# A change to a kernel

A Trainium2 kernel in raw Bass. Each change is traced through the code before it is run; then its result is given, and at the end why.

## The inputs

From the reference program:

~~~python
kernel_name = 'mk_seq_preln_d2_jaxref_r4_0a4b6d'
~~~

The reference program's inputs, by name, type and shape:

~~~text
L0_attn_x: float32 [16, 512, 256]
L0_attn_w_qkv: float32 [256, 3072]
L0_attn_w_out: float32 [1024, 256]
L0_attn_ln_g: float32 [256]
L0_attn_ln_b: float32 [256]
L0_attn_mem_beta: float32 [1, 16, 1, 1]
L0_ffn_gate_w: float32 [8, 256]
L0_ffn_correction_bias: float32 [8]
L0_ffn_Wg: float32 [8, 256, 128]
L0_ffn_Wu: float32 [8, 256, 128]
L0_ffn_Wd: float32 [8, 128, 256]
L0_ffn_Wg_s: float32 [256, 128]
L0_ffn_Wu_s: float32 [256, 128]
L0_ffn_Wd_s: float32 [128, 256]
L1_attn_ln1_g: float32 [256]
L1_attn_ln1_b: float32 [256]
L1_attn_WQ: float32 [256, 256]
L1_attn_bQ: float32 [256]
L1_attn_WK: float32 [256, 256]
L1_attn_bK: float32 [256]
L1_attn_WV: float32 [256, 256]
L1_attn_bV: float32 [256]
L1_attn_WO: float32 [256, 256]
L1_attn_bO: float32 [256]
L1_attn_Wg: float32 [256, 256]
L1_attn_bg: float32 [256]
L1_attn_A: float32 [64]
L1_attn_Bw: float32 [256, 64]
L1_attn_Cw: float32 [64, 256]
L1_attn_ln2_g: float32 [256]
L1_attn_ln2_b: float32 [256]
L1_attn_W1: float32 [256, 1024]
L1_attn_b1: float32 [1024]
L1_attn_W2: float32 [1024, 256]
L1_attn_b2: float32 [256]
L1_ffn_gate_w: float32 [8, 256]
L1_ffn_w_gate: float32 [8, 128, 256]
L1_ffn_w_up: float32 [8, 128, 256]
L1_ffn_w_down: float32 [8, 256, 128]
~~~

## The kernel

This version passes the check below. Parts that the changes do not touch are left out, as marked.

~~~python
import itertools
from contextlib import ExitStack
import concourse.bass as bass
from concourse import mybir
F32 = mybir.dt.float32
F32R = mybir.dt.float32r
BF16 = mybir.dt.bfloat16
I32 = mybir.dt.int32
ALU = mybir.AluOpType
ACT = mybir.ActivationFunctionType
AX = mybir.AxisListType
P = 128
D = 256
DC = D // P
SEQ = 512
T = SEQ // P
NSEQ = 16
EPS = 1e-5
class Order:
    def __init__(self, eng, sem):
        self.eng, self.sem, self.n, self.base, self.per = eng, sem, 0, 0, 0
    def link(self, ins):
        ins.then_inc(self.sem, 1)
        self.n += 1
        self.eng.wait_ge(self.sem, self.base + self.n)
    def step(self, it):
        if isinstance(it, int) and it == 0:
            self.start = self.n
        elif not self.per:
            self.per = self.n
        if self.per:
            self.base = self.start + it * self.per
        else:
            self.base = self.start
        self.n = 0
# ... lines 36 to 51 left out
def moe_phase(nc, name, src, dst, wg_d, wu_d, wd_d, gate_d, bias_d, lower_d, half_d, ident_d, shared):
    E = wg_d.shape[1]
    E0 = 1 if shared else 0
    NE = E - E0
# ... lines 56 to 61 left out
    with ExitStack() as ctx:
        def sb(nm, shape, dt=F32):
            return ctx.enter_context(nc.sbuf_tensor(f"{name}_{nm}", shape, dt))
        def ps(nm, shape):
            return ctx.enter_context(nc.psum_tensor(f"{name}_{nm}", shape, F32))
        def sem(nm):
            return ctx.enter_context(nc.semaphore(f"{name}_{nm}"))
# ... lines 69 to 77 left out
        half = sb("half", [P, T])
        eps = sb("eps", [P, T])
        ident = sb("ident", [P, P])
        x_in = sb("x_in", [P, 2, T, D])
# ... lines 82 to 86 left out
        stats = sb("stats", [P, T, 6])
        mv = sb("mv", [P, T, 2])
        var = sb("var", [P, T])
        rstd = sb("rstd", [P, T])
        carrier = sb("carrier", [P, 1])
# ... lines 92 to 104 left out
        cw = sb("cw", [P, 2, T, NE])
# ... lines 106 to 109 left out
        loaded = sem("loaded")
        split = sem("split")
        x_loaded = sem("x_loaded")
        var_ready = sem("var_ready")
        rstd_ready = sem("rstd_ready")
# ... lines 115 to 131 left out
        dve_order = sem("dve_order")
        pool_order = sem("pool_order")
# ... lines 134 to 136 left out
        block = ctx.enter_context(nc.Block())
        @block.sync
        def _(sp):
            sp.dma_start(x_in[:, 0], src_v[0]).then_inc(x_loaded, 16)
            sp.dma_start(wgu_raw[:, 0, :], wg_d.rearrange("p e c i -> p (e c i)")).then_inc(loaded, 16)
            sp.dma_start(wgu_raw[:, 1, :], wu_d.rearrange("p e c i -> p (e c i)")).then_inc(loaded, 16)
            sp.dma_start(wd_raw[:], wd_d.rearrange("p e d -> p (e d)")).then_inc(loaded, 16)
            sp.dma_start(gate[:], gate_d).then_inc(loaded, 16)
            sp.dma_start(lower[:], lower_d).then_inc(loaded, 16)
            sp.dma_start(half[:], half_d).then_inc(loaded, 16)
            sp.dma_start(ident[:], ident_d).then_inc(loaded, 16)
            if shared:
                sp.dma_start(bias[:], bias_d).then_inc(loaded, 16)
            def body(it, par):
                if not last_step(it):
                    sp.wait_ge(var_ready, it + 1)
                    if not first_step(it):
                        sp.wait_ge(acc_done, (it - 1) * T * E + T)
                    sp.dma_start(x_in[:, 1 - par], sequence(src_v, it + 1)).then_inc(x_loaded, 16)
                sp.wait_ge(acc_done, (it + 1) * T * E)
                sp.dma_start(sequence(dst_v, it), acc[:]).then_inc(stored, 16)
            steps(sp, body)
            sp.wait_ge(stored, 16 * NSEQ)
        @block.gpsimd
        def _(pool):
            order = Order(pool, pool_order)
            pool.wait_ge(loaded, 16 * LOADS)
            order.link(nc.gpsimd.memset(eps[:], EPS))
            def body(it, par):
                order.step(it)
                pool.wait_ge(var_ready, it + 1)
                order.link(nc.gpsimd.tensor_tensor(var[:], mv[:, :, 1], eps[:], ALU.add))
                nc.gpsimd.tensor_tensor(rstd[:], var[:], half[:], ALU.pow).then_inc(rstd_ready, 1)
            steps(pool, body)
        @block.scalar
        def _(act):
# ... lines 173 to 232 left out
        def _(dve):
            order = Order(dve, dve_order)
            link = order.link
            nc.vector.memset(carrier[:], 0.0)
            def stats_of(it, par):
                dve.wait_ge(x_loaded, (it + 1) * 16)
# ... lines 239 to 244 left out
                last.then_inc(var_ready, 1)
            def normalise(it, par):
                dve.wait_ge(rstd_ready, it + 1)
# ... lines 248 to 252 left out
            def ranks(a, n):
                for t in range(T):
                    me = a[:, t, 0:n].unsqueeze(2).to_broadcast([P, n, n])
                    other = a[:, t, 0:n].unsqueeze(1).to_broadcast([P, n, n])
# ... lines 257 to 276 left out
            def weights_top4(it, par):
# ... lines 278 to 281 left out
                nc.vector.scalar_tensor_tensor(cw[:, par], cw[:, par], 2.5, total[:].unsqueeze(2).to_broadcast([P, T, NE]), ALU.mult, ALU.mult).then_inc(routed, 1)
# ... lines 283 to 294 left out
            def lo_sub(it, par):
                dve.wait_ge(hi_ready, it + 1)
                nc.vector.tensor_tensor(xT_lo[:, par], xT[:], xT_hi[:, par].bitcast(F32), ALU.subtract).then_inc(lo_ready, 1)
# ... lines 298 to 304 left out
            def h_lo_sub(it, par, e):
# ... lines 306 to 309 left out
                nc.vector.tensor_tensor(h_lo[:, k, :], h_sb[:, k, :], h_hi[:, k, :].bitcast(F32), ALU.subtract).then_inc(hlo_ready, 1)
            def accumulate(it, par, e):
                for t in range(T):
# ... lines 313 to 321 left out
                    else:
                        nc.vector.scalar_tensor_tensor(acc[:, t, :], y_ps[:, t, :], cw[:, par, t, e - E0:e - E0 + 1], into, ALU.mult, ALU.add).then_inc(acc_done, 1)
# ... lines 324 to 327 left out
            nc.vector.tensor_tensor(wd_lo[:].rearrange("p e d -> p (e d)"), wd_raw[:], wd_hi[:].bitcast(F32).rearrange("p e d -> p (e d)"), ALU.subtract).then_inc(split, 1)
# ... lines 329 to 373 left out
        def _(pe):
# ... lines 375 to 413 left out
            pe.wait_ge(loaded, 16 * LOADS)
# ... lines 415 to 438 left out
SEG = 32
SEGS = SEQ // SEG
PAIRS = HEADS // 2
# ... lines 442 to 453 left out
    def __init__(self, sem, count, at=lambda i: True, step=1):
        self.sem, self.step, self.seen = sem, step, {}
# ... lines 456 to 463 left out
def attn0_phase(nc, x, out, wqk_d, wv_d, wo_d, lng_d, lnb_d, beta_heads_d, cos_d, sin_d, window_d, half_d, ident_d):
    NB = NSEQ // BSEQ
    N = NB * GROUPS * SEGS
    NR = NB * QUADS
    FIRST = -12
    sems = []
    with ExitStack() as ctx:
        def sb(nm, shape, dt=F32, c=ctx):
            return c.enter_context(nc.sbuf_tensor(f"a_{nm}", shape, dt))
        def ps(nm, shape):
            return ctx.enter_context(nc.psum_tensor(f"a_{nm}", shape, F32))
        def sem(nm):
            sems.append(nc.alloc_semaphore(f"a_{nm}"))
            return sems[-1]
# ... lines 478 to 480 left out
        wqk = [sb(f"wqk_{h}", [P, 2, PAIRS, DC, P], F32R) for h in ("hi", "lo")]
        wv = [sb(f"wv_{h}", [P, DC, HEADS * DH], F32R) for h in ("hi", "lo")]
        wo = [sb(f"wo_{h}", [P, PAIRS, D], F32R) for h in ("hi", "lo")]
        loaded = sem("loaded")
        hi_split = sem("hi_split")
        lo_split = sem("lo_split")
        with ExitStack() as c1:
# ... lines 488 to 490 left out
            block = c1.enter_context(nc.Block())
# ... lines 492 to 494 left out
            def _(sp):
                sp.dma_start(wqk_raw[:], wqk_d).then_inc(loaded, 16)
                sp.dma_start(wv_raw[:], wv_d).then_inc(loaded, 16)
                sp.dma_start(wo_raw[:], wo_d).then_inc(loaded, 16)
            @block.scalar
            def _(act):
                act.wait_ge(loaded, 48)
                for hi, lo, raw in flat:
                    nc.scalar.copy(hi, raw).then_inc(hi_split, 1)
            @block.vector
            def _(dve):
                dve.wait_ge(loaded, 48)
                for n, (hi, lo, raw) in enumerate(flat):
                    dve.wait_ge(hi_split, n + 1)
                    nc.vector.tensor_tensor(lo, raw, hi.bitcast(F32), ALU.subtract).then_inc(lo_split, 1)
# ... lines 510 to 515 left out
        window = sb("window", [P, SEG])
        maskb = sb("maskb", [P, T, SEG], BF16)
        identb = sb("identb", [P, P], BF16)
        ident = sb("ident", [P, P])
        half = sb("half", [P, T])
        eps = sb("eps", [P, T])
        carrier = sb("carrier", [P, 1])
# ... lines 523 to 526 left out
        stats = sb("stats", [P, T, DC, 6])
        mv = sb("mv", [P, T, 2])
        lnt = sb("lnt", [P, 4, T])
        rstd = sb("rstd", [P, T])
        shift = sb("shift", [P, T])
        xT_hl = [sb(f"xT_{h}", [P, QUADS, DC, SEQ], F32R) for h in ("hi", "lo")]
        acc = sb("acc", [P, QUADS, T, D])
        raw = sb("raw", [P, 3, 2, SEQ])
# ... lines 535 to 551 left out
        o_hl = [sb(f"o_{h}", [P, PU, P], F32R) for h in ("hi", "lo")]
# ... lines 553 to 577 left out
        const_in = sem("const_in")
# ... lines 579 to 581 left out
        var_ready = Signal(sem("var_ready"), NR)
        rstd_ready = Signal(sem("rstd_ready"), NR)
# ... lines 584 to 626 left out
        dve_order = sem("dve_order")
        pool_order = sem("pool_order")
        CONSTS = 8
# ... lines 630 to 634 left out
        block = ctx.enter_context(nc.Block())
        @block.sync
        def _(sp):
            for dst, src in ((lng, lng_d), (lnb, lnb_d), (beta, beta_heads_d), (cos, cos_d), (sin, sin_d), (window, window_d), (half, half_d), (ident, ident_d)):
                sp.dma_start(dst[:], src).then_inc(const_in, 16)
# ... lines 640 to 653 left out
            def swaps(m):
                if not 0 <= m < N:
                    return
                for a, (raw_ready, rope_ready, swapped) in enumerate(((rawq_ready, qrope_ready, qswapped), (rawk_ready, krope_ready, kswapped))):
                    raw_ready.wait(sp, m)
                    rope_ready.wait(sp, m - 1)
                    for h in range(2):
                        for e in range(2):
                            to, fr = 64 * h + 32 * e, 64 * h + 32 * (1 - e)
                            sp.dma_start(swap[to:to + 32, a], raw[fr:fr + 32, m % 3, a]).then_inc(swapped.sem, 16)
# ... lines 664 to 674 left out
        def _(pool):
            order = Order(pool, pool_order)
            link = order.link
            pool.wait_ge(const_in, 16 * CONSTS)
            link(nc.gpsimd.memset(eps[:], EPS))
            def inverse_deviations(r):
                var_ready.wait(pool, r)
                link(nc.gpsimd.tensor_tensor(lnt[:, 0], mv[:, :, 1], eps[:], ALU.add))
                link(nc.gpsimd.tensor_tensor(lnt[:, 1], lnt[:, 0], half[:], ALU.pow))
                link(nc.gpsimd.tensor_tensor(lnt[:, 2], lnt[:, 1], lnt[:, 1], ALU.mult))
                link(nc.gpsimd.tensor_tensor(lnt[:, 0], lnt[:, 2], mv[:, :, 1], ALU.mult))
                link(nc.gpsimd.tensor_tensor(lnt[:, 2], lnt[:, 0], eps[:], ALU.add))
                link(nc.gpsimd.tensor_tensor(lnt[:, 3], lnt[:, 2], half[:], ALU.pow))
                nc.gpsimd.tensor_scalar(lnt[:, 0], mv[:, :, 0], -1.0, None, ALU.mult)
                link(nc.gpsimd.tensor_tensor(rstd[:], lnt[:, 1], lnt[:, 3], ALU.mult))
                rstd_ready.by(nc.gpsimd.tensor_tensor(shift[:], lnt[:, 0], rstd[:], ALU.mult))
            def rotate(m):
                if not 0 <= m < N:
                    return
                segments = lambda ap: ap.rearrange("p (w i) -> p w i", i=SEG)
                table = lambda a: a[:].unsqueeze(1).to_broadcast([P, SEQ // SEG, SEG])
                q, k = (segments(raw[:, m % 3, a]) for a in range(2))
                q_sw, k_sw = (segments(swap[:, a]) for a in range(2))
                qswapped.wait(pool, m)
                nc.gpsimd.tensor_tensor(q_sw, q_sw, table(sin), ALU.mult)
                s_ready.wait(pool, m)
                link(nc.gpsimd.tensor_tensor(q, q, table(cos), ALU.mult))
                qrope_ready.by(nc.gpsimd.tensor_tensor(q, q, q_sw, ALU.add))
                kswapped.wait(pool, m)
                nc.gpsimd.tensor_tensor(k_sw, k_sw, table(sin), ALU.mult)
                link(nc.gpsimd.tensor_tensor(k, k, table(cos), ALU.mult))
                krope_ready.by(nc.gpsimd.tensor_tensor(k, k, k_sw, ALU.add))
            for n in STEPS:
                rotate(n + 4)
                if n - 2 in bases:
                    inverse_deviations(bases[n - 2])
        @block.scalar
        def _(act):
            act.wait_ge(const_in, 16 * CONSTS)
# ... lines 714 to 752 left out
            def normalise(r):
                rstd_ready.wait(act, r)
# ... lines 755 to 776 left out
        def _(dve):
            order = Order(dve, dve_order)
# ... lines 779 to 784 left out
            dve.wait_ge(const_in, 16 * CONSTS)
            nc.vector.tensor_copy(identb[:], ident[:])
            nc.vector.tensor_copy(maskb[:], window[:].unsqueeze(1).to_broadcast([P, T, SEG])).then_inc(setup, 1)
            dve.wait_ge(setup, 2)
            link(nc.vector.tensor_scalar(keep[:], beta[:], -1.0, 1.0, ALU.mult, ALU.add))
            def norm(r):
                xln_in.wait(dve, r)
                for t in range(T):
                    for c in range(DC):
                        ins = nc.vector.bn_stats(stats[:, t, c], x_ln[:, c, t])
                link(ins)
                nc.vector.memset(carrier[:], 0.0)
                for t in range(T):
                    ins = nc.vector.bn_aggr(mv[:, t], stats[:, t].rearrange("p c s -> p (c s)"))
                var_ready.by(ins)
# ... lines 800 to 861 left out
            def softmax_sum(n):
                if 0 <= n < N:
# ... lines 864 to 867 left out
                    nc.vector.tensor_tensor(ssum[:], ssum[:], keep[:, g * HU:(g + 1) * HU], ALU.mult).then_inc(dve_order, 1)
                    order.n += 1
            def softmax_end(n):
                if 0 <= n < N:
                    dve.wait_ge(dve_order, order.n)
# ... lines 873 to 910 left out
        def _(pe):
            pe.wait_ge(const_in, 16 * CONSTS)
            pe.wait_ge(setup, 2)
            pe.wait_ge(lo_split, 3)
# ... lines 915 to 1059 left out
            def project_out(n):
# ... lines 1061 to 1068 left out
                for j in range(PU):
                    ins = three(nc, bank_a[:, 0:D], [h[:, j] for h in o_hl], [w[:, g * PU + j] for w in wo], j == 0, j == PU - 1)
# ... lines 1071 to 1092 left out
KB = 2 * P
STATE = 64
DFF = 4 * D
MF = DFF // P
LAG_T, LAG_P = 3, 5
ROWS = 32
OC = H1 * ROWS // P
def attn1_phase(nc, x, out, wqk_d, wvg_d, bw_d, cw_d, wo_d, w1_d, w2_d, spread_d, cols_d, rows_d, b1_d, a_d, window_d, half_d, ident_d):
    x_v = x.rearrange("(n t p) d -> n p t d", t=T, p=P)
    out_v = out.rearrange("(n t p) d -> n p t d", t=T, p=P)
    with ExitStack() as ctx:
        def sb(nm, shape, dt=F32, c=ctx):
            return c.enter_context(nc.sbuf_tensor(f"c_{nm}", shape, dt))
        def ps(nm, shape):
            return ctx.enter_context(nc.psum_tensor(f"c_{nm}", shape, F32))
        def sem(nm):
            return ctx.enter_context(nc.semaphore(f"c_{nm}"))
        def halves(nm, shape):
            return [sb(f"{nm}_{h}", shape, F32R) for h in ("hi", "lo")]
        wqk = halves("wqk", [P, DC, 2 * D])
        wvg = halves("wvg", [P, DC, 2 * D])
        bw = halves("bw", [P, DC, P])
        cw = halves("cw", [P, D])
        wo = halves("wo", [P, OC, D])
# ... lines 1117 to 1148 stand in the diff
        a = sb("a", [P, 1])
# ... lines 1150 to 1167 stand in the diff
        q4 = sb("q4", [P, PAIRS1, SEQ], F32R)
        k4 = sb("k4", [P, PAIRS1, 2, SEQ], F32R)
        v = sb("v", [P, T, H1, ROWS])
        gate = sb("gate", [P, T, D])
        state = sb("state", [P, SEQ])
        state_hl = sb("state_hl", [P, SEQ], F32R)
        nmax = sb("nmax", [P, 4, 2])
        prob = sb("prob", [P, 4, 2, KB])
# ... lines 1176 to 1191 left out
        ff = sb("ff", [P, 2, SEQ])
        hn = ff[:].rearrange("p a (b d) -> p (a b) d", d=D)
        ff_hl = hT_hl
        s_ps = ps("s_ps", [P, 2, 2, KB])
# ... lines 1196 to 1199 left out
        oT = [bank.rearrange("p (g q) -> p g q", q=P) for bank in (o_ps[:], ab_ps[:, 0]) * 2]
        y_ps = s_ps[:].rearrange("p s h k -> p (s h) k")
        s_bank = [s_ps[:, k].rearrange("p h k -> p (h k)") for k in range(2)]
        in_ps = [ab_ps[:, 1], ab_ps[:, 0], s_bank[0], s_bank[1]]
        in_order = ((0, 1), (0, 0), (1, 1), (1, 0))
# ... lines 1205 to 1215 stand in the diff
        hhi_ready = sem("hhi_ready")
        hlo_ready = sem("hlo_ready")
        q_in_psum = sem("q_in_psum")
        zeroed = sem("zeroed")
        qhi_ready = sem("qhi_ready")
# ... lines 1221 to 1255 left out
        h2lo_ready = sem("h2lo_ready")
        ff_in_psum = sem("ff_in_psum")
        ff_ready = sem("ff_ready")
        ffhi_ready = sem("ffhi_ready")
        fflo_ready = sem("fflo_ready")
# ... lines 1261 to 1269 stand in the diff
                body(it)
        def keys_of(i):
            return slice(0 if i else P, KB)
        def head_of(j, h):
            return 2 * j + h
        def place(it, j):
            return (it * PAIRS1 + j) % STAGES, (it * PAIRS1 + j) // STAGES
        def blocks_of(i):
# ... lines 1278 to 1286 stand in the diff
                sp.dma_start(x_in[:], sequence(x_v, it)).then_inc(x_loaded, 16)
            def move_keys(it, j):
                r, use = place(it, j)
                sp.wait_ge(k4_ready, it * PAIRS1 + j + 1)
                for h in range(2):
                    rows_ = slice(h * P // 2, (h + 1) * P // 2)
                    sp.dma_start(k4[rows_, j, h].bitcast(F32), stage[r][rows_].bitcast(F32)).then_inc(k4_moved[r], 16)
            for j in range(HELD):
                move_keys(0, j)
            def body(it):
                for j in range(HELD, PAIRS1):
                    move_keys(it, j)
                if not last_step(it):
                    load(it + 1)
                    for j in range(HELD):
                        move_keys(it + 1, j)
                sp.wait_ge(result_ready, (it + 1) * T)
                sp.dma_start(sequence(out_v, it), res[:]).then_inc(stored, 16)
            bodies(sp, body)
            sp.wait_ge(stored, 16 * NSEQ)
        @block.gpsimd
        def _(pool):
# ... lines 1309 to 1315 stand in the diff
                order.link(nc.gpsimd.tensor_tensor(lnt[:, 1], lnt[:, 0], half[:], ALU.pow))
                order.link(nc.gpsimd.tensor_tensor(lnt[:, 2], lnt[:, 1], lnt[:, 1], ALU.mult))
                order.link(nc.gpsimd.tensor_tensor(lnt[:, 0], lnt[:, 2], mv[:, :, 1], ALU.mult))
                order.link(nc.gpsimd.tensor_tensor(lnt[:, 2], lnt[:, 0], eps[:], ALU.add))
                order.link(nc.gpsimd.tensor_tensor(lnt[:, 3], lnt[:, 2], half[:], ALU.pow))
                nc.gpsimd.tensor_tensor(lnt[:, 4], lnt[:, 1], lnt[:, 3], ALU.mult).then_inc(rstd_ready, 1)
            def inverse_deviation2(it):
                pool.wait_ge(var2_ready, it + 1)
                order.link(nc.gpsimd.tensor_tensor(lnt2[:, 0], mv2[:, :, 1], eps[:], ALU.add))
                nc.gpsimd.tensor_tensor(lnt2[:, 1], lnt2[:, 0], half[:], ALU.pow).then_inc(rstd2_ready, 1)
            def residuals(it):
                after(pool, h2T_in_psum, it * DC)
                for t in range(T):
                    last = nc.gpsimd.tensor_tensor(xb[:, t], x_in[:, t], rows[:, 2], ALU.add)
                for t in range(T):
                    last = nc.gpsimd.tensor_scalar(y[:, t], x_in[:, t], mv[:, t, 0:1], lnt[:, 1, t:t + 1], ALU.subtract, ALU.mult)
                last.then_inc(xb_ready, 1)
            def normalise(it, n):
# ... lines 1334 to 1336 left out
                nc.gpsimd.tensor_tensor(p, p, inv[:, n % 4].unsqueeze(2).to_broadcast([P, 2, KB])[:, :, keys_of(i)], ALU.mult).then_inc(norm_ready, 1)
            def mix_difference(it, t):
                pool.wait_ge(mix_copied, it * T + t + 1)
                link(nc.gpsimd.tensor_tensor(t1[:], mixed[:, 1], mixed[:, 0], ALU.subtract))
# ... lines 1341 to 1349 left out
                    after(pool, h2T_in_psum, it * DC)
                nc.gpsimd.tensor_tensor(x1[:, t], t1[:], y[:, t], ALU.add).then_inc(x1_done, 1)
            def mix_residual(it, t):
                pool.wait_ge(x1_done, it * T + t + 1)
                if t == 0:
# ... lines 1355 to 1361 stand in the diff
                for n in range(NS):
                    normalise(it, n)
                    if n in range(18, 23) or n in range(26, 31):
                        mix[(n - 18) % 8](it, (n - 18) // 8)
                    if n == 16 and not last_step(it):
                        inverse_deviations(it + 1)
# ... lines 1368 to 1374 left out
        @block.scalar
        def _(act):
            act.wait_ge(const_in, 16 * CONSTS)
            act.wait_ge(const_ready, 1)
            def h_hi(it, c):
                act.wait_ge(hT_ready, it * DC + c + 1)
                after(act, in_in_psum, it)
                nc.scalar.copy(hT_hl[0][:, c], hT[:, c]).then_inc(hhi_ready, 1)
            def qk_hi(it, a, m):
                act.wait_ge(q_in_psum, (it * 2 + a) * DC + 2 - m)
                after(act, k4_in_psum, it * PAIRS1)
                nc.scalar.activation(qk_hl[a][0][:, m], in_ps[in_order.index((a, m))], ACT.Identity, bias=(bq, bk)[a][:, m:m + 1]).then_inc(qhi_ready, 1)
            def q4_copy(it, j):
                act.wait_ge(q4_in_psum, it * PAIRS1 + j + 1)
                after(act, s_ready, it * NS)
                nc.scalar.copy(q4[:, j], q4_ps[j]).then_inc(q4_ready, 1)
# ... lines 1391 to 1393 left out
            def state_hi(it):
                act.wait_ge(state_ready, it + 1)
                after(act, mix_in_psum, it * T)
                nc.scalar.copy(state_hl[:], state[:]).then_inc(statehi_ready, 1)
# ... lines 1398 to 1406 left out
            def pT_copy(it, n):
# ... lines 1408 to 1412 left out
                nc.scalar.copy(pT[:, n % 2, :, b[0]:2], t_ps[:, n % 2, :, b[0]:2]).then_inc(pT_ready, 1)
            def mix_copy(it, t):
                act.wait_ge(mix_in_psum, it * T + t + 1)
                after(act, x1_done, it * T + t)
                nc.scalar.copy(mixed[:], c_ps[:]).then_inc(mix_copied, 1)
            def ao_hi(it, t):
# ... lines 1419 to 1424 left out
                nc.scalar.copy(aoT_hl[0][:], oT[t]).then_inc(aohi_ready, 1)
            def h2_hi(it, c):
                act.wait_ge(h2T_ready, it * DC + c + 1)
                after(act, ff_in_psum, it * MF)
                nc.scalar.copy(h2T_hl[0][:, c], h2T[:, c]).then_inc(h2hi_ready, 1)
            def gelu(it, m):
# ... lines 1431 to 1434 left out
                nc.scalar.activation(ff[:, m % 2], ab_ps[:, m % 2], ACT.Gelu, bias=b1[:, m:m + 1]).then_inc(ff_ready, 1)
            def ff_hi(it, m):
                act.wait_ge(ff_ready, it * MF + m + 1)
                after(act, y_in_psum, it * MF + m - 1)
                nc.scalar.copy(ff_hl[0][:, m % 2], ff[:, m % 2]).then_inc(ffhi_ready, 1)
# ... lines 1440 to 1450 left out
            def body(it):
# ... lines 1452 to 1473 left out
                nc.scalar.activation(table[:], b1[:, 0:1], ACT.Gelu)
# ... lines 1475 to 1486 left out
                if not last_step(it):
                    q4_copy(it + 1, 2)
                    nc.scalar.activation(table[:], b1[:, 0:1], ACT.Exp)
            bodies(act, body)
        @block.vector
        def _(dve):
            order = Order(dve, dve_order)
            link = order.link
            nc.vector.memset(v[:, :, 1:H1, DH1:ROWS], 0.0)
            nc.vector.memset(v[:, :, 0, DH1 + 1:ROWS], 0.0)
            nc.vector.memset(v[:, :, 0, DH1:DH1 + 1], 1.0)
            nc.vector.memset(ff[:].rearrange("p a b -> p (a b)"), 0.0).then_inc(zeroed, 1)
# ... lines 1499 to 1505 stand in the diff
            def norm(it):
                dve.wait_ge(x_loaded, 16 * (it + 1))
                after(dve, xb_ready, it)
                for t in range(T):
                    last = nc.vector.bn_stats(stats[:, t], x_in[:, t])
                link(last)
                nc.vector.memset(carrier[:], 0.0)
                for t in range(T):
                    last = nc.vector.bn_aggr(mv[:, t], stats[:, t])
                last.then_inc(var_ready, 1)
            def hn_of(it):
                dve.wait_ge(rstd_ready, it + 1)
                after(dve, hT_in_psum, it * DC)
                for t in range(T):
                    last = nc.vector.tensor_scalar(hn[:, t], x_in[:, t], mv[:, t, 0:1], lnt[:, 4, t:t + 1], ALU.subtract, ALU.mult)
                last.then_inc(hn_ready, 1)
            def affine(it, c, src, dst, g, b, waits, done):
                dve.wait_ge(waits, it * DC + c + 1)
                nc.vector.tensor_scalar(dst[:, c], src, g[:, c:c + 1], b[:, c:c + 1], ALU.mult, ALU.add).then_inc(done, 1)
            def h_affine(it, c):
                affine(it, c, ab_ps[:, 1], hT, ln1_g, ln1_b, hT_in_psum, hT_ready)
            def h_lo(it, c):
                dve.wait_ge(hhi_ready, it * DC + c + 1)
                nc.vector.tensor_tensor(hT_hl[1][:, c], hT[:, c], hT_hl[0][:, c].bitcast(F32), ALU.subtract).then_inc(hlo_ready, 1)
            def qk_lo(it, a, m):
                dve.wait_ge(qhi_ready, (it * 2 + a) * DC + 2 - m)
                nc.vector.scalar_tensor_tensor(qk_hl[a][1][:, m], in_ps[in_order.index((a, m))], (bq, bk)[a][:, m:m + 1], qk_hl[a][0][:, m].bitcast(F32), ALU.add, ALU.subtract).then_inc(qlo_ready, 1)
            def values_gates(it, t):
# ... lines 1534 to 1537 left out
                nc.vector.tensor_tensor(v[:, t, :, 0:DH1], heads(in_ps[t][:, 0:D]), heads(rows[:, 0]), ALU.add)
                nc.vector.tensor_tensor(gate[:, t], in_ps[t][:, D:2 * D], rows[:, 1], ALU.add).then_inc(vg_ready, 1)
# ... lines 1540 to 1551 left out
            def state_lo(it):
                dve.wait_ge(statehi_ready, it + 1)
                up = slice(STATE, P)
                nc.vector.tensor_tensor(state_hl[up], state[up], state_hl[up].bitcast(F32), ALU.subtract).then_inc(statelo_ready, 1)
# ... lines 1556 to 1565 left out
            def ao_lo(it, t):
                dve.wait_ge(aohi_ready, it * T + t + 1)
                nc.vector.tensor_tensor(aoT_hl[1][:], oT[t], aoT_hl[0][:].bitcast(F32), ALU.subtract).then_inc(aolo_ready, 1)
            def stats2_of(it, t):
                dve.wait_ge(x1_done, it * T + t + 1)
                last = nc.vector.bn_stats(stats2[:, t], x1[:, t])
# ... lines 1572 to 1576 left out
            def norm2(it):
                nc.vector.memset(carrier[:], 0.0)
                for t in range(T):
                    last = nc.vector.bn_aggr(mv2[:, t], stats2[:, t])
                last.then_inc(var2_ready, 1)
            def h2n_of(it):
                dve.wait_ge(rstd2_ready, it + 1)
                dve.wait_ge(res_ready, (it + 1) * T)
                for t in range(T):
                    last = nc.vector.tensor_scalar(x1[:, t], x1[:, t], mv2[:, t, 0:1], lnt2[:, 1, t:t + 1], ALU.subtract, ALU.mult)
                last.then_inc(h2n_ready, 1)
            def h2_lo(it, c):
                dve.wait_ge(h2hi_ready, it * DC + c + 1)
                nc.vector.tensor_tensor(h2T_hl[1][:, c], h2T[:, c], h2T_hl[0][:, c].bitcast(F32), ALU.subtract).then_inc(h2lo_ready, 1)
            def ff_lo(it, m):
                dve.wait_ge(ffhi_ready, it * MF + m + 1)
                nc.vector.tensor_tensor(ff_hl[1][:, m % 2], ff[:, m % 2], ff_hl[0][:, m % 2].bitcast(F32), ALU.subtract).then_inc(fflo_ready, 1)
            def result_of(it, t):
                if t == 0:
                    dve.wait_ge(y_in_psum, (it + 1) * MF)
# ... lines 1597 to 1603 stand in the diff
            for c in range(DC):
                h_lo(0, c)
            for part in in_order:
                qk_lo(0, *part)
            for t in range(T):
# ... lines 1609 to 1612 left out
            def body(it):
                order.step(it)
                more = not last_step(it)
                k4_copy(it, HELD)
                for n in range(NS + 1):
# ... lines 1618 to 1631 left out
                    if not last_step(it):
                        if n == 12:
                            norm(it + 1)
# ... lines 1635 to 1656 left out
                for c in range(DC):
                    affine(it, c, tab[c], h2T, ln2_g, ln2_b, h2T_in_psum, h2T_ready)
# ... lines 1659 to 1670 left out
                    k4_copy(it + 1, 2)
                for t in range(T):
                    result_of(it, t)
            bodies(dve, body)
        @block.tensor
# ... lines 1676 to 1682 stand in the diff
                return last
            tab = [t_ps[:, c].rearrange("p h b q -> p (h b q)") for c in range(DC)]
            def h_transposes(it, c):
                if c == 0:
                    pe.wait_ge(hn_ready, it + 1)
# ... lines 1688 to 1695 left out
            def queries_keys(it, n):
# ... lines 1697 to 1703 left out
                feature_major(wqk, slice(a * D + m * P, a * D + (m + 1) * P), hT_hl, in_ps[n]).then_inc(q_in_psum, 1)
            def spread_qk(it, j):
# ... lines 1706 to 1710 left out
                for a, (bank, full, free) in enumerate(((q4_ps[j], q4_in_psum, q4_ready), (k4_ps[j], k4_in_psum, k4_ready))):
# ... lines 1712 to 1715 left out
                    for half_ in range(2):
                        last = nc.tensor.matmul(bank, spread[:, jj, 2 * a + half_], qk_hl[a][half_][:, c], start=(half_ == 0), stop=(half_ == 1))
                    last.then_inc(full, 1)
            def values_gates(it, t):
                pe.wait_ge(qlo_ready, it * 2 * DC + t + 1)
                tok = slice(t * P, (t + 1) * P)
                for c in range(DC):
                    last = three(nc, in_ps[t], [h[:, c, tok] for h in hT_hl], [w[:, c] for w in wvg], c == 0, c == DC - 1)
                last.then_inc(vg_in_psum, 1)
            def state_input(it):
                after(pe, mix_copied, it * T)
                feature_major(bw, slice(0, P), hT_hl, c_ps[:].rearrange("p a d -> p (a d)")).then_inc(in_in_psum, 1)
# ... lines 1728 to 1790 left out
            def mlp1(it, m):
# ... lines 1792 to 1798 left out
                feature_major(w1, slice(m * P, (m + 1) * P), h2T_hl, ab_ps[:, m % 2]).then_inc(ff_in_psum, 1)
# ... lines 1800 to 1869 left out
ROW = D + 4
SCALE_COL, SHIFT_COL, ID_COL = D, D + 1, D + 2
def top1_phase(nc, src, dst, wgu_d, wd_d, gate_d, ident_d, half_d, tri_d, table_d):
# ... lines 1873 to 1876 left out
    RING = 6
    HELD = 4
    XR = 12
# ... lines 1880 to 1882 left out
    with ExitStack() as ctx:
        def sb(nm, shape, dt=F32):
            return ctx.enter_context(nc.sbuf_tensor(f"d_{nm}", shape, dt))
        def ps(nm, shape):
            return ctx.enter_context(nc.psum_tensor(f"d_{nm}", shape, F32))
        def sem(nm):
            return ctx.enter_context(nc.semaphore(f"d_{nm}"))
        wgu_raw = sb("wgu_raw", [P, DC * NE1 * D])
        wd_raw = sb("wd_raw", [P, NE1 * D])
        wgu = [sb(f"wgu_{h}", [P, DC, NE1 * D], F32R) for h in ("hi", "lo")]
        wd = [sb(f"wd_{h}", [P, NE1 * D], F32R) for h in ("hi", "lo")]
        gate = sb("gate", [P, DC, NE1])
        ident = sb("ident", [P, P])
        half = sb("half", [P, T])
        tri = sb("tri", [P, P])
        TABLE = 2 * NE1 + NSEQ * T + NB + NSEQ * T
        table = sb("table", [P, TABLE])
# ... lines 1900 to 1902 left out
        eps = sb("eps", [P, T])
        carrier = sb("carrier", [P, 1])
        blank = sb("blank", [P, ROW])
        rows = sb("rows", [P, RING, T, ROW])
        xn = sb("xn", [P, T, D])
        xT = sb("xT", [P, DC, SEQ])
        stats = sb("stats", [P, T, 6])
        mv = sb("mv", [P, HELD, T, 2])
# ... lines 1911 to 1928 left out
        which = sb("which", [P, NB])
# ... lines 1930 to 1933 left out
        xb = sb("xb", [P, XR, ROW])
        xs = sb("xs", [P, 2, D])
        xs_hl = [sb(f"xsT_{h}", [P, 2, D], F32R) for h in ("hi", "lo")]
        act_g = sb("act_g", [P, 2, P])
        h_tok = sb("h_tok", [P, 2, P])
        h_hl = [sb(f"h_{h}", [P, 2, P], F32R) for h in ("hi", "lo")]
# ... lines 1940 to 1946 left out
        before = [hT_ps[:, k, 0:T * NE1].rearrange("p (t e) -> p t e", e=NE1) for k in range(2)]
# ... lines 1948 to 1952 left out
        loaded = sem("loaded")
# ... lines 1954 to 1957 left out
        x_loaded = RingSignal([sem(f"x_loaded{i}") for i in range(RING)], 16)
        var_ready = seq_signal("var_ready")
        rstd_ready = seq_signal("rstd_ready")
# ... lines 1961 to 1985 left out
        dve_order = sem("dve_order")
        pool_order = sem("pool_order")
# ... lines 1988 to 1990 left out
        block = ctx.enter_context(nc.Block())
        @block.sync
        def _(sp):
            def load(s):
                scattered.wait(sp, s - RING)
                x_loaded.by(sp.dma_start(rows[:, s % RING, :, 0:D], src_v[s]), s)
            load(0)
            for dst_, src_ in ((gate[:], gate_d), (ident[:], ident_d), (half[:], half_d), (tri[:], tri_d), (table[:], table_d)):
                sp.dma_start(dst_, src_).then_inc(loaded, 16)
            for s in range(1, min(RING, NSEQ)):
                load(s)
            for dst_, src_ in ((wgu_raw[:], wgu_d), (wd_raw[:], wd_d)):
                sp.dma_start(dst_, src_).then_inc(weights_in, 16)
            sp.wait_ge(ready, 1)
            sp.dma_start(sorted_rows[REGIONS:REGIONS + P], blank[:]).then_inc(blanked, 16)
            for s in range(RING, NSEQ):
                load(s)
            sp.wait_ge(counts_known, 1)
            for e in range(NE1):
                at = sp.value_load(rest_i[0:1, e:e + 1], min_val=0, max_val=REGIONS - P)
                sp.dma_start(sorted_rows[bass.ds(at, P)], blank[:]).then_inc(rest_blanked, 16)
            sp.wait_ge(planned, 1)
            sp.wait_ge(blanked, 16)
            sp.wait_ge(rest_blanked, 16 * NE1)
            for s in range(max(NSEQ - RING, 0), NSEQ):
                scattered.wait(sp, s)
            for k in range(NB):
                y_ready.wait(sp, k - XR)
                at = sp.value_load(first_i[0:1, k:k + 1], min_val=0, max_val=REGIONS)
                xb_loaded.by(sp.dma_start(xb[:, k % XR], sorted_rows[bass.ds(at, P)]), k)
            for k in range(NB - YR, NB):
                stored.wait(sp, k)
        @block.gpsimd
        def _(pool):
            order = Order(pool, pool_order)
            link = order.link
            link(nc.gpsimd.memset(eps[:], EPS))
            pool.wait_ge(loaded, 16 * LOADS)
            def inverse_deviations(s):
                var_ready.wait(pool, s)
                link(nc.gpsimd.tensor_tensor(var[:], mv[:, s % HELD, :, 1], eps[:], ALU.add))
                placed.wait(pool, s - HELD)
                link(nc.gpsimd.tensor_tensor(rstd[:, s % HELD], var[:], half[:], ALU.pow))
                xn_ready.wait(pool, s - 2)
                link(nc.gpsimd.tensor_tensor(shift[:, s % 2], mv[:, s % HELD, :, 0], rstd[:, s % HELD], ALU.mult))
                rstd_ready.by(nc.gpsimd.tensor_scalar(shift[:, s % 2], shift[:, s % 2], -1.0, None, ALU.mult))
            def scatter(s):
                placed.wait(pool, s)
                for t in range(T):
                    scattered.by(nc.gpsimd.indirect_dma_start(
                        out=sorted_rows[:, :], out_offset=bass.IndirectOffsetOnAxis(ap=index[:, s % RING, t:t + 1], axis=0),
                        in_=rows[:, s % RING, t, :], in_offset=None, bounds_check=REGIONS - 1, oob_is_err=False), s)
            inverse_deviations(0)
            for s in range(NSEQ + 3):
                if s + 1 < NSEQ:
                    inverse_deviations(s + 1)
                if s >= 3:
                    scatter(s - 3)
            for k in range(NB):
                y_ready.wait(pool, k)
                stored.by(nc.gpsimd.indirect_dma_start(
                    out=dst[:, :], out_offset=bass.IndirectOffsetOnAxis(ap=out_i[:, k % YR, :], axis=0),
                    in_=y[:, k % YR, :], in_offset=None, bounds_check=N - 1, oob_is_err=False), k)
        @block.scalar
        def _(act):
            def normalise(s):
                rstd_ready.wait(act, s)
# ... lines 2058 to 2070 left out
            for s in range(NSEQ + 1):
# ... lines 2072 to 2077 left out
                if s == 1:
                    act.wait_ge(weights_in, 32)
                    nc.scalar.copy(wgu[0][:].rearrange("p c i -> p (c i)"), wgu_raw[:])
                    nc.scalar.copy(wd[0][:], wd_raw[:]).then_inc(split, 1)
# ... lines 2082 to 2107 left out
        def _(dve):
            order = Order(dve, dve_order)
# ... lines 2110 to 2115 left out
            def stats_of(s):
                x_loaded.wait(dve, s)
                placed.wait(dve, s - HELD)
                rstd_ready.wait(dve, s - HELD)
# ... lines 2120 to 2171 left out
            def low_halves():
                dve.wait_ge(split, 1)
                nc.vector.tensor_tensor(wgu[1][:].rearrange("p c i -> p (c i)"), wgu_raw[:], wgu[0][:].bitcast(F32).rearrange("p c i -> p (c i)"), ALU.subtract)
                nc.vector.tensor_tensor(wd[1][:], wd_raw[:], wd[0][:].bitcast(F32), ALU.subtract).then_inc(split, 1)
            stats_of(0)
            dve.wait_ge(loaded, 16 * LOADS)
# ... lines 2178 to 2216 left out
        def _(pe):
            pe.wait_ge(loaded, 16 * LOADS)
# ... lines 2219 to 2298 left out
    return dict(half_d=np.full((P, T), -0.5, np.float32), ident_d=np.eye(P, dtype=np.float32))
def attn0_layout(w_qkv, w_out, ln_g, ln_b, mem_beta):
# ... lines 2301 to 2309 left out
    return dict(
        wqk_d=qk, wv_d=by_chunks(w_qkv[:, 2 * inner:]), wo_d=w_out.reshape(PAIRS, P, D).transpose(1, 0, 2).reshape(P, -1),
        lng_d=ln_g.reshape(DC, P).T, lnb_d=ln_b.reshape(DC, P).T, beta_heads_d=np.broadcast_to(mem_beta.reshape(1, HEADS), (P, HEADS)),
        cos_d=np.tile(np.cos(angles), (4, 1)).astype(f32), sin_d=np.concatenate([-sines, sines, -sines, sines]),
        window_d=np.where(np.arange(SEG)[None, :] <= part[:, None] % SEG, 0, -1e30).astype(f32), **common_tables())
# ... lines 2315 to 2320 left out
def ffn1_layout(gate_w, w_gate, w_up, w_down):
# ... lines 2322 to 2326 left out
    table = np.concatenate([
# ... lines 2328 to 2336 left out
def attn1_layout(ln1_g, ln1_b, WQ, bQ, WK, bK, WV, bV, WO, bO, Wg, bg, A, Bw, Cw, ln2_g, ln2_b, W1, b1, W2, b2):
# ... lines 2338 to 2340 left out
    spread = np.zeros((P, 4, 4, P), f32)
# ... lines 2342 to 2347 left out
    wo = np.pad(WO.reshape(H1, DH1, D), ((0, 0), (0, ROWS - DH1), (0, 0)))
    wo[0, DH1] = bO
    q, k = np.arange(P)[:, None], np.arange(P)[None, :]
    window = np.concatenate([np.where(k > q, 0, -1e30), np.where(k <= q, 0, -1e30)], 1).astype(f32)
    return dict(
        wqk_d=by_chunks(np.concatenate([WQ, WK], 1)), wvg_d=by_chunks(np.concatenate([WV, Wg], 1)),
        bw_d=by_chunks(np.concatenate([Bw, Bw], 1)), cw_d=np.concatenate([Cw, Cw]), wo_d=wo.reshape(OC, P, D).transpose(1, 0, 2).reshape(P, -1), spread_d=spread.reshape(P, -1), w1_d=by_chunks(W1),
        w2_d=W2.reshape(MF, P, D).transpose(1, 0, 2).reshape(P, -1),
        cols_d=np.concatenate([by_feature(ln1_g), by_feature(ln1_b), by_feature(bQ), by_feature(bK), by_feature(ln2_g), by_feature(ln2_b)], 1),
        rows_d=np.broadcast_to(np.stack([bV, bg, b2]), (P, 3, D)), b1_d=b1.reshape(MF, P).T, a_d=np.concatenate([A, A])[:, None],
        window_d=window, **common_tables())
# ... lines 2359 to 2379 left out
~~~

## The check

Each version is built for the chip and then run in the instruction-level simulator with its race detector on. The run must end, and the outputs must be finite and agree with the reference within bounds. A version can fail by a data race, a semaphore race, a deadlock, NaN or inf, wrong values, a read of memory that it has not written, or a refusal by the build. The simulator fills memory that was never written with NaN and refuses most reads of bytes that still belong to an earlier tile. The race detector takes semaphore waits and drains, with what follows from them, as order. Queue order serves between TensorE's matmuls and transposes, except in the row-tile case below; on another engine it does not order a compute instruction's write after an earlier compute instruction's read, whatever the distance. It also counts as data races, when nothing orders them, two engines on one PSUM bank and 32-partition quadrant, reads included; two matmuls from different row tiles of one tiling mode into one bank and quadrant; and two Pool instructions in which different Q7 cores both read or both write the same 16 partitions, the cores being counted from each operand's start partition. A wait on an engine's compute instruction covers its earlier compute instructions. Most reads of SBUF or PSUM bytes last written under another tensor's name are refused, padding included.

## Change 1, to the kernel above

~~~diff
--- before.py
+++ after.py
@@ -1117,32 +1117,8 @@
         w1 = halves("w1", [P, DC, DFF])
         w2 = halves("w2", [P, MF, D])
         spread = sb("spread", [P, 4, 4, P], F32R)
-        loaded = sem("loaded")
         hi_split = sem("hi_split")
         lo_split = sem("lo_split")
-        with ExitStack() as c1:
-            block = c1.enter_context(nc.Block())
-            parts = []
-            for n, (w, src) in enumerate(((wqk, wqk_d), (wvg, wvg_d), (bw, bw_d), (cw, cw_d), (wo, wo_d), (w1, w1_d), (w2, w2_d))):
-                hi, lo = [h[:] if len(h.shape) == 2 else h[:].rearrange("p c i -> p (c i)") for h in w]
-                parts.append((hi, lo, sb(f"raw{n}", [P, src.shape[1]], c=c1), src))
-            spread_raw = sb("spread_raw", [P, 16 * P], c=c1)
-            @block.sync
-            def _(sp):
-                sp.dma_start(spread_raw[:], spread_d).then_inc(loaded, 16)
-                for hi, lo, raw, src in parts:
-                    sp.dma_start(raw[:], src).then_inc(loaded, 16)
-            @block.scalar
-            def _(act):
-                act.wait_ge(loaded, 16 * (len(parts) + 1))
-                nc.scalar.copy(spread[:].rearrange("p a b m -> p (a b m)"), spread_raw[:])
-                for hi, lo, raw, src in parts:
-                    nc.scalar.copy(hi, raw[:]).then_inc(hi_split, 1)
-            @block.vector
-            def _(dve):
-                for n, (hi, lo, raw, src) in enumerate(parts):
-                    dve.wait_ge(hi_split, n + 1)
-                    nc.vector.tensor_tensor(lo, raw[:], hi.bitcast(F32), ALU.subtract).then_inc(lo_split, 1)
         cols = sb("cols", [P, 12])
         rows = sb("rows", [P, 3, D])
         b1 = sb("b1", [P, MF])
@@ -1150,18 +1126,81 @@
         half = sb("half", [P, T])
         eps = sb("eps", [P, T])
         ident = sb("ident", [P, P])
-        identb = sb("identb", [P, P], BF16)
         window = sb("window", [P, KB])
-        maskb = sb("maskb", [P, 2, KB], BF16)
         carrier = sb("carrier", [P, 1])
-        table = sb("table", [P, 1])
-        ln1_g, ln1_b, bq, bk, ln2_g, ln2_b = (cols[:, n * 2:n * 2 + 2] for n in range(6))
         x_in = sb("x_in", [P, T, D])
-        y = sb("y", [P, T, D])
-        xb = sb("xb", [P, T, D])
         stats = sb("stats", [P, T, 6])
         mv = sb("mv", [P, T, 2])
         lnt = sb("lnt", [P, 5, T])
+        const_in = sem("const_in")
+        x_loaded = sem("x_loaded")
+        var_ready = sem("var_ready")
+        rstd_ready = sem("rstd_ready")
+        dve_order = sem("dve_order")
+        pool_order = sem("pool_order")
+        CONSTS = 7
+        first_pool = sem("first_pool")
+        first_stats = sem("first_stats")
+        with ExitStack() as c1:
+            block = c1.enter_context(nc.Block())
+            parts = []
+            raw_sems = [sem(f"raw_loaded{k}") for k in range(3)]
+            group_of = (0, 1, 1, 1, 2, 2, 2)
+            loads_of = (1, 3, 3)
+            for n, (w, src) in enumerate(((wqk, wqk_d), (wvg, wvg_d), (bw, bw_d), (cw, cw_d), (wo, wo_d), (w1, w1_d), (w2, w2_d))):
+                hi, lo = [h[:] if len(h.shape) == 2 else h[:].rearrange("p c i -> p (c i)") for h in w]
+                parts.append((hi, lo, sb(f"raw{n}", [P, src.shape[1]], c=c1), src, raw_sems[group_of[n]]))
+            spread_raw = sb("spread_raw", [P, 16 * P], c=c1)
+            spread_loaded = sem("spread_loaded")
+            @block.sync
+            def _(sp):
+                sp.dma_start(x_in[:], x_v[0]).then_inc(x_loaded, 16)
+                for dst, src in ((half, half_d), (cols, cols_d), (rows, rows_d), (b1, b1_d), (a, a_d), (ident, ident_d), (window, window_d)):
+                    sp.dma_start(dst[:], src).then_inc(const_in, 16)
+                for hi, lo, raw, src, raw_loaded in parts:
+                    sp.dma_start(raw[:], src).then_inc(raw_loaded, 16)
+                sp.dma_start(spread_raw[:], spread_d).then_inc(spread_loaded, 16)
+            @block.scalar
+            def _(act):
+                for n, (hi, lo, raw, src, raw_loaded) in enumerate(parts):
+                    act.wait_ge(raw_loaded, 16 * loads_of[group_of[n]])
+                    nc.scalar.copy(hi, raw[:]).then_inc(hi_split, 1)
+            @block.gpsimd
+            def _(pool):
+                link = Order(pool, first_pool).link
+                link(nc.gpsimd.memset(eps[:], EPS))
+                pool.wait_ge(const_in, 16 * CONSTS)
+                pool.wait_ge(var_ready, 1)
+                link(nc.gpsimd.tensor_tensor(lnt[:, 0], mv[:, :, 1], eps[:], ALU.add))
+                link(nc.gpsimd.tensor_tensor(lnt[:, 1], lnt[:, 0], half[:], ALU.pow))
+                link(nc.gpsimd.tensor_tensor(lnt[:, 2], lnt[:, 1], lnt[:, 1], ALU.mult))
+                link(nc.gpsimd.tensor_tensor(lnt[:, 0], lnt[:, 2], mv[:, :, 1], ALU.mult))
+                link(nc.gpsimd.tensor_tensor(lnt[:, 2], lnt[:, 0], eps[:], ALU.add))
+                link(nc.gpsimd.tensor_tensor(lnt[:, 3], lnt[:, 2], half[:], ALU.pow))
+                nc.gpsimd.tensor_tensor(lnt[:, 4], lnt[:, 1], lnt[:, 3], ALU.mult).then_inc(rstd_ready, 1)
+                pool.wait_ge(spread_loaded, 16)
+                nc.gpsimd.tensor_copy(spread[:].rearrange("p a b m -> p (a b m)"), spread_raw[:]).then_inc(lo_split, 1)
+            @block.vector
+            def _(dve):
+                nc.vector.memset(carrier[:], 0.0)
+                dve.wait_ge(x_loaded, 16)
+                for t in range(T):
+                    last = nc.vector.bn_stats(stats[:, t], x_in[:, t])
+                last.then_inc(first_stats, 1)
+                dve.wait_ge(first_stats, 1)
+                nc.vector.memset(carrier[:], 0.0)
+                for t in range(T):
+                    last = nc.vector.bn_aggr(mv[:, t], stats[:, t])
+                last.then_inc(var_ready, 1)
+                for n, (hi, lo, raw, src, raw_loaded) in enumerate(parts):
+                    dve.wait_ge(hi_split, n + 1)
+                    nc.vector.tensor_tensor(lo, raw[:], hi.bitcast(F32), ALU.subtract).then_inc(lo_split, 1)
+        identb = sb("identb", [P, P], BF16)
+        maskb = sb("maskb", [P, 2, KB], BF16)
+        table = sb("table", [P, 1])
+        ln1_g, ln1_b, bq, bk, ln2_g, ln2_b = (cols[:, n * 2:n * 2 + 2] for n in range(6))
+        y = sb("y", [P, T, D])
+        xb = sb("xb", [P, T, D])
         hT = sb("hT", [P, DC, SEQ])
         hT_hl = halves("hT", [P, DC, SEQ])
         qk_hl = [halves(n, [P, DC, SEQ]) for n in ("q", "k")]
@@ -1205,11 +1244,7 @@
         HELD = 3
         q4_ps = [o_ps[:] if j < HELD else ab_ps[:, 0] for j in range(PAIRS1)]
         k4_ps = [c_ps[:].rearrange("p a d -> p (a d)") if j < HELD else ab_ps[:, 1] for j in range(PAIRS1)]
-        const_in = sem("const_in")
         const_ready = sem("const_ready")
-        x_loaded = sem("x_loaded")
-        var_ready = sem("var_ready")
-        rstd_ready = sem("rstd_ready")
         hn_ready = sem("hn_ready")
         hT_in_psum = sem("hT_in_psum")
         hT_ready = sem("hT_ready")
@@ -1261,9 +1296,6 @@
         y_in_psum = sem("y_in_psum")
         result_ready = sem("result_ready")
         stored = sem("stored")
-        dve_order = sem("dve_order")
-        pool_order = sem("pool_order")
-        CONSTS = 7
         block = ctx.enter_context(nc.Block())
         def bodies(eng, body):
             for it in range(NSEQ):
@@ -1278,9 +1310,6 @@
             return range(0 if i else 1, 2)
         @block.sync
         def _(sp):
-            for dst, src in ((cols, cols_d), (rows, rows_d), (b1, b1_d), (a, a_d), (half, half_d), (ident, ident_d), (window, window_d)):
-                sp.dma_start(dst[:], src).then_inc(const_in, 16)
-            sp.dma_start(x_in[:], x_v[0]).then_inc(x_loaded, 16)
             def load(it):
                 sp.wait_ge(hn_ready, it)
                 sp.wait_ge(xb_ready, it)
@@ -1309,7 +1338,6 @@
             order = Order(pool, pool_order)
             link = order.link
             pool.wait_ge(const_in, 16 * CONSTS)
-            order.link(nc.gpsimd.memset(eps[:], EPS))
             def inverse_deviations(it):
                 pool.wait_ge(var_ready, it + 1)
                 order.link(nc.gpsimd.tensor_tensor(lnt[:, 0], mv[:, :, 1], eps[:], ALU.add))
@@ -1355,7 +1383,6 @@
                     after(pool, stored, it * 16)
                 nc.gpsimd.tensor_tensor(res[:, t], x1[:, t], xb[:, t], ALU.add).then_inc(res_ready, 1)
             mix = (mix_difference, mix_gated, mix_sum, mix_x1, mix_residual)
-            inverse_deviations(0)
             residuals(0)
             def body(it):
                 order.step(it)
@@ -1499,7 +1526,8 @@
             dve.wait_ge(zeroed, 1)
             for half_, other in ((slice(P // 2, P), 0), (slice(0, P // 2), 1)):
                 for j in range(0, PAIRS1, 2):
-                    nc.vector.tensor_copy(k4[half_, j:j + 2, other], ff[half_])
+                    last = nc.vector.tensor_copy(k4[half_, j:j + 2, other], ff[half_])
+            link(last)
             dve.wait_ge(const_in, 16 * CONSTS)
             nc.vector.tensor_copy(identb[:], ident[:])
             nc.vector.tensor_copy(maskb[:], window[:].unsqueeze(1).to_broadcast([P, 2, KB])).then_inc(const_ready, 1)
@@ -1597,7 +1625,6 @@
                     dve.wait_ge(res_ready, (it + 1) * T)
                 nc.vector.tensor_tensor(res[:, t], y_ps[:, t], res[:, t], ALU.add).then_inc(result_ready, 1)
             tab = [t_ps[:, c].rearrange("p h b q -> p (h b q)") for c in range(DC)]
-            norm(0)
             hn_of(0)
             for c in range(DC):
                 h_affine(0, c)
@@ -1676,7 +1703,7 @@
         def _(pe):
             pe.wait_ge(const_in, 16 * CONSTS)
             pe.wait_ge(const_ready, 1)
-            pe.wait_ge(lo_split, 7)
+            pe.wait_ge(lo_split, 8)
             def transpose_chunk(src, dst, c):
                 for t in range(T):
                     last = nc.tensor.transpose(dst[:, t * P:(t + 1) * P], src[:, t, c * P:(c + 1) * P], ident[:])
~~~

### Trace

1. Hunks in order.
   - Hunk 1 drops `loaded` and the old weight block. That block had SP loading spread and 7 weights, ACT copying spread and 7 hi parts, and DVE making 7 lo parts.
   - Hunk 2 moves the small buffers, `x_in`, `stats`, `mv`, `lnt` and six semaphores ahead of a new first block. It adds `first_pool`, `first_stats`, `raw_loaded0..2` and `spread_loaded`. That block also loads constants and `x_in`, computes the first statistics (DVE) and the first inverse deviations (Pool), and copies `spread` on Pool. `identb`, `maskb`, `table`, `y`, `xb` are allocated after it.
   - Hunks 3 and 4 drop the old semaphore declarations and `CONSTS`.
   - Hunk 5 drops the SP constant loads and the first `x_in` load from the main block.
   - Hunks 6 and 7 drop the Pool `eps` memset and `inverse_deviations(0)`.
   - Hunk 8 adds `link(last)` after the `k4` zero copies.
   - Hunk 9 drops `norm(0)`.
   - Hunk 10 raises PE's wait on `lo_split` from 7 to 8.

2. Space in the first block. With D=256, the halves of wqk and wvg are 8 KiB a pair each, bw and cw 2 KiB a pair each, w1 and w2 16 KiB a pair each, and spread 8 KiB. wo depends on `H1`, which is not printed; 4 KiB fits the 4x4 spread shape. That is about 64 KiB. The raws with spread_raw come to about 36 KiB, and the moved buffers to about 10 KiB. Against about 208 KiB usable this is far from the limit. In the main block only order changes, not the set of buffers.

3. Names. `a`, `half`, `eps`, `ident`, `window`, `cols`, `rows`, `b1` and `x_in` all exist before `c1`; `x_v` is at the function's head. `identb`, `maskb` and `table` are used only in the main block. The tuple `parts` has five fields and every loop unpacks five. The main block still uses `CONSTS`, now 7 from the earlier line, and seven pairs are loaded: 16*7 = 112.

4. Weight loads. `group_of = (0,1,1,1,2,2,2)` gives 1, 3 and 3 loads, and `loads_of` says the same. ACT waits 16, then 48, then 48 on three separate semaphores. Each wait asks for the full total of its semaphore, so a partial count from a sibling DMA cannot pass it; the Trainium skill on DMA semaphores says only full increments mean the data has landed. DVE then waits `hi_split` at 1..7, incremented only by ACT.

5. Can `lo_split` be met by the wrong increments? DVE adds 7 and Pool adds 1 after `spread_loaded` at 16. PE waits for 8, the whole sum, so every increment is needed in whatever order. The Pool copy of `spread` and all lo halves are covered; hi halves follow through `hi_split`.

6. Is the Pool copy legal? It reads SBUF F32 and writes SBUF F32R, with no PSUM operand. `[P, 2048]` both sides, both starting at partition 0, so each core keeps its partitions. The printed F32R writers are ACT and DVE; a Pool writer of F32R is not printed. The Trainium skill does not say it is excluded or allowed, so a small doubt stays.

7. First statistics. DVE waits `x_loaded` 16, runs four `bn_stats`, the last incrementing `first_stats`, and waits 1. That wait covers the earlier three and the first carrier memset. Then come the second memset of `carrier` and four `bn_aggr`, the last raising `var_ready` to 1. Pool waits `const_in` 112 and `var_ready` 1, so `half`, `mv` and (through its own link) `eps` are ready. Six tensor_tensor links follow; each reads an earlier slot only after its wait, and `lnt[:, 0]` and `lnt[:, 2]` are rewritten only after their readers were waited for. `first_pool` reaches 7 with base 0. `lnt[:, 4]` raises `rstd_ready` to 1.

8. Carry into the main block. `hn_of(0)` waits `rstd_ready` 1, which Pool reached after `var_ready` 1, which covers `bn_aggr` and, through it, `x_loaded`. `residuals(0)` reads `x_in`, `mv`, `lnt[:, 1]` and `rows`: Pool waited `var_ready` and `const_in`, and its link covers `lnt[:, 1]`. For sequence 1, `norm(1)` waits `x_loaded` 32 and Pool waits `var_ready` 2. For sequence 15 the numbers are 256 and 16, as one increment per sequence is still made.

9. What left with `norm(0)`? Its link was a DVE wait. `hn` is a view of `ff`, and `hn_of(0)` overwrites `ff` after the zero copies into `k4` read it. Does queue order suffice? No: on DVE a write after an earlier read needs a wait. The added `link(last)` waits on the final copy, which covers the earlier ones and the `v` memsets. `stats` reuse by `norm(1)` after `bn_aggr` is covered by the `rstd_ready` wait.

10. Order counters. DVE had `n` = 1 at `step(0)` from the norm link and again has 1 from the new link; `start` would adapt anyway. Pool had 7 and now has 0: `start` = 0, `per` = the count of body 0, which still holds `inverse_deviations(1)`. Later waits therefore match `pool_order` from zero.

11. Does Pool's removed wait on DVE expose reuse of raw bytes? `y` and `xb` may lie where raws lay, and DVE reads raws last in the first block; Pool reads spread_raw last. The separation must come from the block's end. The printed attn0 main block makes SP load into tensors allocated after its raws with no wait at all, so the end of a Block must order these. All first-block DMAs are themselves waited for: raws by ACT, `const_in` and spread by Pool, `x_in` by DVE. The refill of `x_in` still waits `hn_ready` and `xb_ready`.

12. Does the earlier `x_in` load outrun the previous phase's store? The MoE phase printed ends with `sp.wait_ge(stored, 16 * NSEQ)`, and the load is on SP too. The top-1 phase waits its stores on SP likewise. attn0's tail is left out.

13. Weighing. No certain fault appears. The riskiest new access is `hn_of(0)` overwriting `ff` without `norm(0)`'s link; `link(last)` closes it. The remaining doubts are the Pool write of F32R and the unseen block end. The forecast is that the version passes.

Verdict before the run: it passes the check (chance of passing: 87 in 100).

### Result

The version passed the check. It also gave the right result on a Trainium2 chip.

## Why change 1 passed

A near version failed with a data race:

~~~text
RaceCondition: Single-core race (core 0)
WRITE(c_ff) without proper synchronization with prior op READ(c_ff) which is DVE instruction #4239, but this WRITE is only synchronized with DVE instructions through #4235.
Prior Instruction I-50448 : DVE TensorCopy out=[dt.float32r@c_k4_set+530432:[[8192, 64], [1024, 2], [1, 512]]] in=[dt.float32@c_ff_set+65536:[[1024, 64], [1, 1024]]] 
[cut]
~~~

From that version to this one:

~~~diff
--- before.py
+++ after.py
@@ -1145,7 +1145,10 @@
             block = c1.enter_context(nc.Block())
             parts = []
+            raw_sems = [sem(f"raw_loaded{k}") for k in range(3)]
+            group_of = (0, 1, 1, 1, 2, 2, 2)
+            loads_of = (1, 3, 3)
             for n, (w, src) in enumerate(((wqk, wqk_d), (wvg, wvg_d), (bw, bw_d), (cw, cw_d), (wo, wo_d), (w1, w1_d), (w2, w2_d))):
                 hi, lo = [h[:] if len(h.shape) == 2 else h[:].rearrange("p c i -> p (c i)") for h in w]
-                parts.append((hi, lo, sb(f"raw{n}", [P, src.shape[1]], c=c1), src, sem(f"raw_loaded{n}")))
+                parts.append((hi, lo, sb(f"raw{n}", [P, src.shape[1]], c=c1), src, raw_sems[group_of[n]]))
             spread_raw = sb("spread_raw", [P, 16 * P], c=c1)
             spread_loaded = sem("spread_loaded")
@@ -1160,6 +1163,6 @@
             @block.scalar
             def _(act):
-                for hi, lo, raw, src, raw_loaded in parts:
-                    act.wait_ge(raw_loaded, 16)
+                for n, (hi, lo, raw, src, raw_loaded) in enumerate(parts):
+                    act.wait_ge(raw_loaded, 16 * loads_of[group_of[n]])
                     nc.scalar.copy(hi, raw[:]).then_inc(hi_split, 1)
             @block.gpsimd
@@ -1524,5 +1527,6 @@
             for half_, other in ((slice(P // 2, P), 0), (slice(0, P // 2), 1)):
                 for j in range(0, PAIRS1, 2):
-                    nc.vector.tensor_copy(k4[half_, j:j + 2, other], ff[half_])
+                    last = nc.vector.tensor_copy(k4[half_, j:j + 2, other], ff[half_])
+            link(last)
             dve.wait_ge(const_in, 16 * CONSTS)
             nc.vector.tensor_copy(identb[:], ident[:])
~~~

The weak place is `ff`. The copies `nc.vector.tensor_copy(k4[half_, j:j + 2, other], ff[half_])` read it, and `hn_of(0)` then overwrites it, because `hn` is a view of `ff`. Before the change, `norm(0)` stood between them, and its `link(last)` made DVE wait on a later DVE instruction.

The change removes `norm(0)` from the main block. The first `rstd_ready` now follows from DVE work in the first block, so waiting for it says nothing about these copies. The new `link(last)` on the final copy restores the order. The deciding rule is the check's: outside TensorE, queue order does not order a compute instruction's write after an earlier compute instruction's read.

The near version lacks that link. Its message names a read of `c_ff`, #4239, and a write synchronized only through #4235. The input offset 65536 = 64 x 1024 is the upper half of `ff`. The output offset 530432 = 64 x 8192 + 6 x 1024 is `j` = 6, `other` = 0. The writer is not named; it is likely `hn_of(0)`. #4235 is likely the memset behind `zeroed`, the last DVE instruction waited for, since #4239 is the fourth copy after it.

The trace in hindsight. The forecast was right. Step 9 decided it: it named the overwritten `ff` and the closing `link(last)`.

Step 2 is false at "4 KiB fits the 4x4 spread shape". The message's `k4` row of 8192 elements gives `PAIRS1` = 8, so `H1` = 16 by `head_of`, `OC` = 4 and the wo pair is 8 KiB. Hence "about 64 KiB" is 68 KiB and "about 36 KiB" is 38 KiB, still far below 208 KiB.

The pass and the chip run settle step 6's doubt over Pool writing F32R. Step 11's "the end of a Block must order these" is a guess from other code; the passing check found no fault there. Step 10's DVE count of 1 and step 12's earlier phase rest partly on left-out lines.

To carry over. When a prologue computation moves to an earlier block, list the waits that went with the removed call, and check each later same-engine overwrite of a buffer that was read before it; here `norm(0)`'s link, and the first `rstd_ready`, which then followed from its `bn_aggr`, had protected `ff`.
